# A change to a kernel

A Trainium2 kernel in raw Bass. Each change is traced through the code before it is run; then its result is given, and at the end why.

## The inputs

From the reference program:

~~~python
kernel_name = 'mk_gnn_preln_d4_gnn_r8_5c6352'
~~~

The reference program's inputs, by name, type and shape:

~~~text
x: float32 [3750, 256]
src: int32 [63750]
dst: int32 [63750]
edge_attr_64: float32 [63750, 64]
edge_type_8: int32 [63750]
L0_gnn_conv_weights: float32 [8, 4, 256, 64]
L0_gnn_attn_l: float32 [8, 4, 64]
L0_gnn_attn_r: float32 [8, 4, 64]
L0_gnn_h_bias: float32 [256]
L1_gnn_W: float32 [256, 10]
L1_gnn_bias: float32 [10]
L1_gnn_cluster_emb: float32 [10, 256]
L2_gnn_eps: float32 []
L2_gnn_ee_w1: float32 [64, 256]
L2_gnn_ee_b1: float32 [256]
L2_gnn_ee_w2: float32 [256, 256]
L2_gnn_ee_b2: float32 [256]
L2_gnn_w1: float32 [256, 1024]
L2_gnn_b1: float32 [1024]
L2_gnn_g1: float32 [1024]
L2_gnn_be1: float32 [1024]
L2_gnn_w2: float32 [1024, 1024]
L2_gnn_b2: float32 [1024]
L2_gnn_g2: float32 [1024]
L2_gnn_be2: float32 [1024]
L2_gnn_w3: float32 [1024, 256]
L2_gnn_b3: float32 [256]
L2_gnn_bn_g: float32 [256]
L2_gnn_bn_b: float32 [256]
L3_gnn_gamma: float32 [256]
L3_gnn_beta: float32 [256]
L3_gnn_W_l: float32 [256, 256]
L3_gnn_b_l: float32 [256]
L3_gnn_W_r: float32 [256, 256]
~~~

## The kernel

This version passes the check below. Parts that the changes do not touch are left out, as marked.

~~~python
from contextlib import ExitStack
import concourse.bass as bass
from concourse import mybir
P = 128
F32 = mybir.dt.float32
BF16 = mybir.dt.bfloat16
I32 = mybir.dt.int32
ALU = mybir.AluOpType
ACT = mybir.ActivationFunctionType
AX = mybir.AxisListType.X
DVE = mybir.EngineType.DVE
PE = mybir.EngineType.PE
BIG = 1e30
LN_EPS = 1e-5
class Steps:
    def __init__(self, eng, sem):
        self.eng, self.sem, self.n, self.u, self.per = eng, sem, 0, None, 0
    def __call__(self, ins):
        self.n += 1
        ins.then_inc(self.sem, 1)
        self.eng.wait_ge(self.sem, self.n if self.u is None else self.u * self.per + self.n)
# ... lines 22 to 26 left out
def gnn(nc, x, src, dst, edge_attr, edge_type, conv_w, attn_l, attn_r, h_bias, gcn_w, gcn_b, cluster,
# ... lines 28 to 31 left out
    R, H, _, DH = conv_w.shape
    RH = R * H
    K = gcn_w.shape[1]
    HID = w1.shape[1]
    ED = edge_attr.shape[1]
# ... lines 37 to 42 left out
    T = LB * LT
    IT = T // 10
    IL = IT // 2
# ... lines 46 to 49 left out
    RW = D + H
    NB = 20
    NS = T // NB
    HB_ = H * NB
# ... lines 54 to 59 left out
    NE = T // 4
# ... lines 61 to 64 left out
    key_d = nc.dram_tensor("key_d", (T * P,), F32).ap()
    xb_d = nc.dram_tensor("xb_d", (NPAD, D), F32).ap()
    with ExitStack() as ctx:
        def sb(name, shape, dt=F32):
            return ctx.enter_context(nc.sbuf_tensor(name, shape, dt))
        def sem(name):
            return ctx.enter_context(nc.semaphore(name))
        PS = ctx.enter_context(nc.psum_tensor("PS", [P, 8, 512], F32))
        X = sb("X", [P, NT, D])
        SUMS = sb("SUMS", [P, 5, AW])
        SL = sb("SL", [P, 10, D])
        OHB = sb("OHB", [P, 1280])
        AL = sb("AL", [P, 2048])
        BG = sb("BG", [P, 15872])
        DREL = sb("DREL", [P, T + 5])
        IDXST = sb("IDXST", [P, T], I32)
        IDXS = sb("IDXS", [P, T], I32)
        BASE = sb("BASE", [1, T], I32)
        VAL = sb("VAL", [P, T], BF16)
        IDENT = sb("IDENT", [P, P])
        IOTA = sb("IOTA", [P, P])
        IOTP = sb("IOTP", [P, 2])
        EPSC = sb("EPSC", [P, 1])
        W1A = sb("W1A", [ED + 1, D])
        EW2 = sb("EW2", [P, 2, D])
        GW = sb("GW", [P, 2, K])
        CE = sb("CE", [K, D])
        CW = sb("CW", [P, K])
        GB = sb("GB", [P, K])
        STAT = sb("STAT", [P, 2, 12])
        XST = sb("XST", [P, NT, 6])
        MV = sb("MV", [P, NT, 2])
        RS = sb("RS", [P, NT])
        NBI = sb("NBI", [P, NT])
        DG = sb("DG", [P, NT])
        COL = sb("COL", [P, 16])
        COL8 = sb("COL8", [P, 4, KH])
        SM = sb("SM", [P, 2, 8])
        YM = sb("YM", [P, 2, 8])
# ... lines 104 to 109 stand in the diff
        B2C, B1C, CSUM, CB2, SC2 = COL[:, 0:2], COL[:, 2:4], COL[:, 4:6], COL[:, 6:8], COL[:, 8:9]
        ACF = ACC.rearrange("p a n -> p (a n)")
        HSF = HS.rearrange("p a n -> p (a n)")
        XF = X[:, :, :].rearrange("p t n -> p (t n)")
        SLF = SL[:, :, :].rearrange("p a n -> p (a n)")
        WALL = ACF[:, 0:4096].rearrange("p (c n) -> p c n", c=2)
        ATT = ACF[:, 4096:8192].rearrange("p (i n) -> p i n", i=2)
        STAGE = ACF[:, 4096:4096 + 2 * R * RW].rearrange("p (i r n) -> p i r n", i=2, r=R)
        D80 = ACF[0:HB_, 8256:8256 + NS * P].bitcast(I32).rearrange("p (b e) -> p b e", e=P)
        TF, STF = (HSF[0:LT, 5280 + 512 * i:5792 + 512 * i] for i in range(2))
        RELQ = HSF[0:LT, 6304:6560].bitcast(BF16)
        KFR, KBR, JNR = (HSF[0:1, 5280 + 264 * i:5544 + 264 * i].bitcast(BF16)[:, 0:NS * (NB + 1)]
                         .rearrange("o (b k) -> o b k", b=NS) for i in range(3))
        DI, SI, TI = (SLF[0:LT, 512 * i:512 * i + 512].bitcast(I32) for i in range(3))
        DF, SF = (SLF[0:LT, 1536 + 512 * i:2048 + 512 * i] for i in range(2))
        RELF = SLF[0:LT, 0:512]
        TM = HSF[:, 0:T * R].rearrange("p (t r) -> p t r", r=R)
        OHT = HSF[:, 4000:5280].bitcast(BF16).rearrange("p (h q e) -> p h q e", h=2, q=2)
        ELS = HSF[:, 6560:6560 + NT * RH].rearrange("p (t r) -> p t r", r=RH)
        CONT = SLF[0:HB_, 0:1614].bitcast(BF16)[:, 0:NS * (P + 1)].rearrange("p (b e) -> p b e", b=NS)
        HB = SLF[:, 1664:1664 + D]
        EXT = SLF[:, 1920:1920 + 2 * NB * (H + 1)].rearrange("p (i k c) -> p i k c", i=2, k=NB)
        SEL = SLF[0:HB_, 2120:2504].rearrange("p (c n) -> p c n", c=3)
        ET = XF[:, 0:HB_]
        FS, MX, GX = (XF[0:HB_, 128 + P * i:256 + P * i] for i in range(3))
        ARG, EXS = XF[0:HB_, 512:513 + P], XF[0:HB_, 704:705 + P]
        SFR, SBR, KF4, KB4 = (XF[0:1, 896 + 128 * i:896 + 128 * i + H * (NB + 1)] for i in range(4))
        CFB = XF[0:1, 1408:1408 + 2 * HB_].rearrange("o (i n) -> o i n", i=2)
        FOLLOWS, FOLLOWED, JOINS = (XF[0:1, 1600 + 264 * i:1864 + 264 * i].bitcast(BF16)[:, 0:NS * (NB + 1)]
                                    .rearrange("o (b k) -> o b k", b=NS) for i in range(3))
        SOFT_TILES = 10
# ... lines 141 to 147 stand in the diff
        SOON = CT * IT
        CB = 20
        LEAD = 85
# ... lines 151 to 159 stand in the diff
        SA = BG[:, 2 * NPAD:15872]
        RB = [v.bitcast(BF16).rearrange("p (h e) -> p h e", h=2) for v in (SA[:, 6144:6784], SA[:, 7296:7936])]
        QR = SA[0:1, 6784:6784 + T].bitcast(I32)
        TMP = OHB[:, 0:10 * RH].rearrange("p (h n) -> p h n", h=2)
        ER = SA[:, 2048:2048 + NT * RH]
        ERB = SA[:, 3200:3200 + (NT + 1) * 3 * RH // 2].bitcast(BF16)
        AW_ = SA[:, 3072:3200].rearrange("p (c n) -> p c n", c=2)
        JR, WR, KR, LR = (BG[0:1, 512 * i:512 * i + T + 1] for i in range(4))
        HTR = BG[:, 15360:15872].rearrange("p (i c n) -> p i c n", i=2, c=2)
        HT1 = BG[:, 0:NT * D].rearrange("p (i c n) -> p i c n", i=NT, c=2)
# ... lines 170 to 178 stand in the diff
        OWN3 = BG[0:LT, 11344:11344 + LB * K3 // 2].bitcast(BF16).rearrange("p (b a k) -> p b a k", b=LB, a=3)
        TILE0 = BG[0:LT, 11404:11404 + NT]
        ZOWN = BG[:, 11464:11464 + NT * K].rearrange("p (t k) -> p t k", k=K)
        YS = BG[:, 12300:12300 + NT * K3 // 2].bitcast(BF16).rearrange("p (t a k) -> p t a k", a=3, k=K)
        Y = BG[:, 12800:12800 + NT * K].rearrange("p (t k) -> p t k", k=K)
        Z = BG[:, 13100:13100 + NT * K].rearrange("p (t k) -> p t k", k=K)
        ZM = BG[:, 13400:13400 + NT]
        W1S = BG[:, 0:2048].rearrange("p (c n) -> p c n", c=2)
        BR = [BG[:, 2048:3072], BG[:, 3072:4096]]
        B3R, GNR, BNR = (BG[:, 4096 + D * i:4096 + D * (i + 1)] for i in range(3))
        W2S = BG[:, 4864:13056].rearrange("p (c n) -> p c n", c=KH)
        W3S = BG[:, 13056:15104].rearrange("p (c n) -> p c n", c=KH)
        STRS = [SLF[0:K, 0:20 * P], BG[0:K, 10240:10240 + 10 * P]]
        ZR = AL[:, :].rearrange("p (i n) -> p i n", i=2)
        H1T = SLF[:, 0:2048].rearrange("p (i c n) -> p i c n", i=2, c=KH)
        HIN = OHB[:, 0:512].rearrange("p (i c n) -> p i c n", i=2, c=2)
        H2R = OHB[:, 512:1024].rearrange("p (i n) -> p i n", i=2)
        WRAW = AG[:, 1, 0:1024].rearrange("p (w o n) -> p w o n", w=2, o=2)
        WLR = AG[:, 1, 1024:2048].rearrange("p (w c n) -> p w c n", w=2, c=2)
        BLR = AG[:, 1, 2048:2304]
        GMR, BTR = BG[:, 15104:15360], OHB[:, 1024:1280]
        HR = SLF[:, 2048:2560].rearrange("p (i n) -> p i n", i=2)
        PART = [HS[:, 0, 0:NPAD].bitcast(BF16), HS[:, 1, 0:NPAD].bitcast(BF16), AG[:, 0, 0:NPAD].bitcast(BF16)]
        ZRO = SA[:, 0:AD // 4].bitcast(BF16)
        KEY0, TCOL, MULT0 = SA[:, 1088:1088 + T], SA[:, 4688:4688 + T], SA[:, 5188:5188 + T]
        KEYR = SLF[:, 0:2 * CT * P].rearrange("p (i k n) -> p i k n", i=2, k=CT)
        SAME0 = SLF[:, 2 * CT * P:5 * CT * P // 2].bitcast(BF16).rearrange("p (k n) -> p k n", k=CT)
        IDENTB = IOTA[:, 0:P // 2].bitcast(BF16)
        SG = BG[:, 0:2 * NPAD].rearrange("p (c n) -> p c n", c=2)
        VB = OHB[:, 0:1024].rearrange("p (c n) -> p c n", c=2)
        VBK = OHB[0:K3, 0:512]
        REST = OHB[:, :].rearrange("p (t n) -> p t n", t=5)
        SPLIT3 = BG[:, 2048:13568].bitcast(BF16).rearrange("p (t a n) -> p t a n", t=NT, a=3)
        def slots(*places):
            return [v[:, o:o + 512].bitcast(BF16) for v, o in places]
        AR = [slots(*((BG, 512 * k) for k in range(7))),
              slots(*((AL, 512 * k) for k in range(4)), *((BG, 13568 + 512 * k) for k in range(3))),
              slots(*((SUMS[:, 2, :], 2304 + 512 * k) for k in range(2)), *((AL, 512 * k) for k in range(4)),
                    (SUMS[:, 2, :], 3328))]
        NR = 7
        GROUPS = [(1024 * g, min(1024, 512 + N - 1024 * g)) for g in range(-(-AD // 1024))]
        S = {}
        def s(name):
            if name not in S:
                S[name] = sem(name)
# ... lines 224 to 230 stand in the diff
            "cw_ps", "base_ps", "f0_den", "n1_ps", "own_tp", "f1_tp", "w3_ps"))}
        DVE_MARKS = {n: i + 1 for i, n in enumerate((
            "relq_ready", "prep_ready", "aw_ready", "er_parts", "base_row", "er_all",
            "gat_start", "edge_start", "loop_done", "dg_in", "y_ready", "own_ready", "z_shift",
            "z_soft"))}
        PS_E = PS[0:HB_, 7, 0:P]
        PS_FIRST, PS_LAST = (PS[0:1, 7, 256 + i * H * (NB + 1):256 + (i + 1) * H * (NB + 1)] for i in range(2))
        PS_EX = PS[:, 7, 424:424 + HB_]
        PS_RESC = PS[:, 7, 504:507]
        PS_CARRY = PS[0:HB_, 7, 508:510]
        EDGE_TURN, EDGE_HIDDEN = PS[:, 6, 0:2 * P], PS[:, 6, :]
        PS_DEN = PS[:, 2, 0:NT * H3]
        PS_SUMS1 = [PS[:, i, 0:D] for i in range(2)]
        PS_ROW1 = [PS[:, 3 + i, 0:D] for i in range(2)]
        PS_LOGIT = PS[:, 5, 0:NT * K]
        PS_CB2 = PS[:, 6, 0:2]
        def adj(p, g, t):
            return (p * len(GROUPS) + g) * NT + t
        def adjacency_here(eng, p, g, t):
            n = adj(p, g, t)
            eng.wait_ge(s(f"a_in{n % NR}"), 16 * (n // NR + 1))
            return AR[p][n % NR]
        def mine(eng, ins, name, value):
            ins.then_inc(s(name), 1)
            eng.wait_ge(s(name), value)
        def pairs(eng, step=None, per=0):
            assert NJ % 3 == 0
            first = step.n if step else 0
            with eng.Fori(0, NJ // 3) as w:
                for b in range(3):
                    if step:
                        step.enter(3 * w + b, per)
                    yield 3 * w + b
                    if step:
                        assert step.n - first == per
# ... lines 266 to 268 left out
        def counted_at(n):
            b, k = n // NB, n % NB
            c = SOON + CB * b + k * CB // NB
            new = (k + 1) * CB // NB > k * CB // NB
            return c if new and c < T else None
        def ring(t):
            return SL[:, t % 10, :]
        def bc(ap, shape):
            return ap.broadcast_to(shape)
# ... lines 278 to 281 left out
        def _(sp):
            def load(dst_ap, src_ap, name):
                sp.dma_start(dst_ap, src_ap).then_inc(s(name), 16)
            def row(ap, n):
                return ap.partition_broadcast(n)
            sp.wait_ge(s("edge_pads"), 4)
# ... lines 288 to 293 left out
            for h in range(H):
# ... lines 295 to 301 left out
            sp.wait_ge(s("x_tail_zero"), 1)
            load(X[0:NTAIL, NT - 1, :], x[(NT - 1) * P:N, :], "x_in")
            for c in range(2):
                load(WALL[:, c, :].rearrange("p (r d) -> p r d", r=RH),
                     conv_w.rearrange("r h i d -> i (r h) d")[c * P:(c + 1) * P], "conv_in")
            load(ATT[:, 0, :], row(attn_l.rearrange("r h d -> (r h d)"), P), "conv_in")
            load(ATT[:, 1, :], row(attn_r.rearrange("r h d -> (r h d)"), P), "conv_in")
            with nc.allow_non_contiguous_dma(reason="small weight columns"):
                load(W1A[0:ED, :], ee_w1, "small_in")
                load(W1A[ED:ED + 1, :], ee_b1.rearrange("(o n) -> o n", o=1), "small_in")
                load(EW2[:, :, :], ee_w2.rearrange("(c p) n -> p c n", p=P), "small_in")
                load(GW[:, :, :], gcn_w.rearrange("(c p) n -> p c n", p=P), "small_in")
                load(CE[:, :], cluster, "small_in")
                load(GB[:, :], row(gcn_b, P), "small_in")
                load(B2C, ee_b2.rearrange("(c p) -> p c", p=P), "small_in")
                load(B1C, ee_b1.rearrange("(c p) -> p c", p=P), "small_in")
                load(SC2, eps.partition_broadcast(P), "small_in")
                for c in range(2):
                    load(ZR[:, 0, c * K:(c + 1) * K], cluster.rearrange("k (c p) -> c p k", p=P)[c], "small_in")
                for i, a in enumerate((g1, be1, g2, be2)):
                    load(COL8[:, i, :], a.rearrange("(c p) -> p c", p=P), "small_in")
            sp.wait_ge(s("dve_mark"), DVE_MARKS["relq_ready"])
            load(rel_d.rearrange("(b t e) -> t b e", b=LB, e=P), RELQ.rearrange("t (b e) -> t b e", b=LB), "rel_out")
            load(key_d.rearrange("(b t e) -> t b e", b=LB, e=P), KEYT.rearrange("t (b e) -> t b e", b=LB), "key_out")
            sp.wait_ge(s("n0_tp"), NT)
            load(HB, row(h_bias, P), "hb_in")
            sp.wait_ge(s("rel_out"), 16)
            sp.wait_ge(s("key_out"), 16)
            with sp.Fori(0, IT // 2) as w:
                for b in range(2):
                    u = 2 * w + b
                    for h in range(2):
                        sp.wait_ge(s("oht_ready"), 2 * u + h + 1)
                        load(RB[b][:, h, :], rel_d[bass.ds((10 * u + 5 * h) * P, 5 * P)].partition_broadcast(P),
                             f"rows{b}_in{h}")
                    sp.wait_ge(s("val_ready"), u + 1)
# ... lines 338 to 344 stand in the diff
                load(EA[v % 3][:, 0:n, :], edge_attr[4 * v * P:(4 * v + n) * P, :].rearrange("(k p) f -> p k f", p=P),
# ... lines 346 to 351 stand in the diff
            x_back(0, SOFT_TILES, "x_back0")
            sp.wait_ge(s("dve_mark"), DVE_MARKS["loop_done"])
            x_back(SOFT_TILES, NT, "x_back1")
            def adjacency(p, g, t):
                n, (c0, w) = adj(p, g, t), GROUPS[g]
                if n >= NR:
                    sp.wait_ge(s("a_used"), n - NR + 1)
                load(AR[p][n % NR][:, 0:w], a_d[t * P:(t + 1) * P, c0:c0 + w], f"a_in{n % NR}")
            def adjacency_from(p, first, last):
                for g in range(len(GROUPS)):
                    for t in range(NT):
                        if first <= g * NT + t < last:
                            adjacency(p, g, t)
            every = len(GROUPS) * NT
            for k in range(4):
                sp.wait_ge(a_set[k], 16 * len(range(k, TR, 4)))
            sp.wait_ge(s("dve_mark"), DVE_MARKS["y_ready"])
            adjacency_from(0, 0, every)
            adjacency_from(1, 0, NR)
            sp.wait_ge(s("a_used"), every)
            load(W1S, w1.rearrange("(c p) n -> p c n", p=P), "mlp_in")
            for q in range(NT // 5):
                adjacency_from(1, max(NR, 5 * q - 5), 5 * q)
                sp.wait_ge(s("n2_hr"), 5 * q + 5)
                k = 5 * q % 10
                load(h2_d[5 * q * P:5 * (q + 1) * P, :].rearrange("(t p) d -> p t d", p=P),
                     SL[:, k:k + 5, :], f"h2_out{q % 2}")
            adjacency_from(1, NT - 5, every - NT)
            def w2_rows(c):
                load(W2S[:, c, :], w2[c * P:(c + 1) * P, :], "mlp_late")
            for t in range(NT):
                adjacency(1, len(GROUPS) - 1, t)
                if t == 8 + NR - 1:
                    for v, a in ((BR[0], b1), (BR[1], b2), (B3R, b3), (GNR, bn_g), (BNR, bn_b), (GMR, gamma), (BTR, beta)):
                        load(v, row(a, P), "mlp_bias")
# ... lines 387 to 389 left out
            for c, used in ((5, 24), (6, 26), (7, 29)):
                sp.wait_ge(s("a_used"), 2 * every - NT + used)
                w2_rows(c)
            sp.wait_ge(s("a_used"), 2 * every)
            sp.wait_ge(s("mlp_in"), 16)
            load(W3S, w3.rearrange("(c p) n -> p c n", p=P), "mlp_in")
            for i in range(2):
                sp.wait_ge(s(f"h2_out{i}"), 16 * 3)
            for j in pairs(sp):
                for i in range(2):
                    sp.wait_ge(s(f"h2r_free{i}"), j + 1)
# ... lines 401 to 406 left out
            for i in range(2):
                sp.wait_ge(s(f"m_y{i}"), NJ)
            adjacency_from(2, 3, every)
            for q in range(NT // 5):
                sp.wait_ge(s("o_ready"), 5 * q + 5)
# ... lines 412 to 414 left out
            sp.wait_ge(s("out"), 16 * (NT // 5 + 1))
            for i in range(2):
                sp.wait_ge(s(f"stage_out{i}"), 16 * NJ)
        @block.gpsimd
        def _(pool):
# ... lines 420 to 431 left out
            for t in range(NT):
                pool.dma_start(rows(a_d, t).rearrange("p (a n) -> p a n", a=2),
                               bc(ZRO.unsqueeze(1), [P, 2, AD // 2])).then_inc(s("a_zero"), 16)
            pool.wait_ge(s("n0_tp"), NT)
            step(pool.memset(SEL, 0.0))
            for a in range(3):
                step(pool.affine_select(out=SEL[:, 0, :], in_=SEL[:, 0, :], compare_op=ALU.not_equal, fill=1.0,
                                        base=NB * (a * (H + 1) + 1), pattern=[[-NB, P]], channel_multiplier=1))
# ... lines 440 to 463 left out
            pool.wait_ge(s("dve_mark"), DVE_MARKS["er_all"])
# ... lines 465 to 483 left out
        def _(act):
# ... lines 485 to 516 left out
            act.activation(SUMS[:, :, :].rearrange("p a n -> p (a n)"), bc(EPSC[:, 0:1], [P, 5 * AW]), ACT.Copy,
# ... lines 518 to 521 left out
            def soft_take(b):
                act.wait_ge(s("ex_ps"), b + 1)
                act.activation(EXT[:, b % 2, :, 1:H + 1].rearrange("p k h -> p h k"),
                               PS_EX.rearrange("p (h k) -> p h k", h=H), ACT.Copy).then_inc(s("ex_sb"), 1)
            def edge_turned(v):
# ... lines 527 to 530 left out
                act.activation(EAT[v % 2][0:ED, 0::2, :], turned[0:ED, :, :], ACT.Copy).then_inc(s("ea_t"), 1)
                act.activation(EAT[v % 2][0:ED, 1::2, :], turned[ED:2 * ED, :, :], ACT.Copy).then_inc(s("ea_t"), 1)
            def edge_relu(v, q):
# ... lines 534 to 536 left out
                act.activation(HM[v % 2][:, 2 * q:2 * q + 2, :], EDGE_HIDDEN.rearrange("p (k n) -> p k n", k=2),
# ... lines 538 to 546 left out
            for b in range(NS):
                act.wait_ge(s("ex_sb"), b + 1)
                for k in range(NB):
# ... lines 550 to 552 left out
                    for q in range(H):
# ... lines 554 to 558 left out
                    if k % 4 == 2 and v + 1 < NE:
                        edge_relu(v + 1, 0)
                    if k % 4 == 3 and v + 2 < NE:
# ... lines 562 to 568 left out
            act.wait_ge(s("dve_mark"), DVE_MARKS["dg_in"])
# ... lines 570 to 588 left out
            act.wait_ge(s("dve_mark"), DVE_MARKS["z_shift"])
            act.activation(Z, Z, ACT.Exp).then_inc(s("z_exp"), 1)
            act.wait_ge(s("dve_mark"), DVE_MARKS["z_soft"])
# ... lines 592 to 695 left out
        def _(pe):
            def turn(out_ap, in_ap, k):
                return pe.transpose(out_ap, in_ap, IDENT[0:k, 0:k])
            pe.sem_inc(s("agg_ps"), 20)
            pe.wait_ge(s("const_ready"), 3)
            pe.wait_ge(s("dve_mark"), DVE_MARKS["prep_ready"])
            for bank, a in enumerate((RELF, SF, STF, TF)):
                for b in range(LB):
                    last = turn(PS[:, bank, b * LT:(b + 1) * LT], a[:, b * P:(b + 1) * P], LT)
            for bank, q in ((4, 0), (5, 2)):
                for b in range(LB):
                    last = turn(PS[0:1, bank, b * LT:(b + 1) * LT], QC[:, q, b:b + 1], LT)
            for bank, e in ((6, 0), (7, P - 1)):
                for b in range(LB):
                    last = turn(PS[0:1, bank, b * LT:(b + 1) * LT], DF[:, b * P + e:b * P + e + 1], LT)
            last.then_inc(s("prep_t"), 1)
            pe.wait_ge(s("prep_used"), 1)
            def turn_ring(l, t):
# ... lines 714 to 717 left out
                turn(PS[:, bank, 0:P], ring(t)[:, 0:P], P)
                turn(PS[:, bank, P:D], ring(t)[:, P:D], P).then_inc(s(f"n{l}_tp"), 1)
            pe.wait_ge(s("dve_mark"), DVE_MARKS["aw_ready"])
# ... lines 721 to 751 left out
            pe.wait_ge(s("dve_mark"), DVE_MARKS["base_row"])
            pe.matmul(PS[:, 3, 0:T], ONES[0:1, :], BROW, start=True, stop=True).then_inc(s("pe_mark"), 1)
            halves = 0
            for n in range(4 * NT):
                table_part(n // 4, n % 4)
                if halves * 4 * NT <= n * 2 * IT:
                    u, h = halves // 2, halves % 2
                    if h == 0:
                        _, qs = nc.values_load_multi_w_load_instructions(
                            QR[:, 10 * u:10 * u + 10], engines=[PE], min_val=0, max_val=(NT - 1) * 3 * RH,
                            skip_runtime_bounds_check_because="clamped to the last node tile when it was computed")
                    er_half(u, h, qs)
                    halves += 1
            assert halves == 2 * IT
            def soft_turn(b):
                pe.wait_ge(s("e_in"), b + 1)
                turn(PS_E, ET, P).then_inc(s("e_ps"), 1)
            def soft_ends(b):
                pe.wait_ge(s("m_local"), b + 1)
                ident = IDENT[0:HB_, 0:HB_].rearrange("p (h k) -> p h k", h=H)
                pe.matmul(PS_FIRST.rearrange("o (h k) -> o h k", h=H)[:, :, 0:NB], MX[:, 0:1], ident, is_transpose=True,
                          start=True, stop=True)
                pe.matmul(PS_LAST.rearrange("o (h k) -> o h k", h=H)[:, :, 1:NB + 1], MX[:, P - 1:P], ident,
                          is_transpose=True, start=True, stop=True).then_inc(s("ends_ps"), 1)
            def soft_carry(b):
                pe.wait_ge(s("carry"), b + 1)
                for i in range(2):
                    last = turn(PS_CARRY[:, i:i + 1], CFB[:, i, :], 1)
                last.then_inc(s("carry_ps"), 1)
            def soft_back(b):
                pe.wait_ge(s("e_exp"), b + 1)
                turn(PS_EX, EXS[:, 0:P], HB_)
                pe.matmul(PS_RESC[:, 0:1], SEL[:, 0, :], EXS[:, P:P + 1], start=True, stop=False)
                pe.matmul(PS_RESC[:, 0:1], IDENT[0:1, :], ONES[0:1, 0:1], start=False, stop=True)
                for c in range(1, 3):
                    last = pe.matmul(PS_RESC[:, c:c + 1], SEL[:, c, :], EXS[:, P:P + 1], start=True, stop=True)
                last.then_inc(s("ex_ps"), 1)
# ... lines 789 to 797 stand in the diff
                pe.matmul(at[0:EXW, 0:P], EXB[b % 2][:, k * H3:k * H3 + EXW], OHBF[:, k % 10, :, 1], start=True, stop=True)
                for c in range(2):
                    last = pe.matmul(at[:, (c + 1) * P:(c + 2) * P], RING[:, b % 3, k, c * P:(c + 1) * P],
                                     OH[:, k % 10, :], start=True, stop=True)
                last.then_inc(s("agg_ps"), 1)
            pe.wait_ge(s("sel_ready"), 1)
            def net_turn(v):
                pe.wait_ge(s(f"ea_in{v % 3}"), 16 * (v // 3 + 1) + (16 if v == NE - 1 else 0))
                if v == 1:
                    pe.wait_ge(s("ea_t"), 2)
                if v >= 2:
                    pe.wait_ge(s("hid_ready"), 2 * (v - 1) + 1)
                for k in range(2):
                    last = turn(EDGE_TURN[:, k * P:(k + 1) * P],
                                EA[v % 3][:, 2 * k:2 * k + 2, :].rearrange("p k f -> p (k f)"), P)
                last.then_inc(s("ea_used"), 1)
            def hidden(v, q):
                if v == 0 or q == 1:
                    pe.wait_ge(s("ea_t"), 2 * min(v + 2, NE))
                if v + q >= 1:
                    pe.wait_ge(s("hid_ready"), 2 * v + q)
                for k in range(2):
                    last = pe.matmul(EDGE_HIDDEN[:, k * D:(k + 1) * D], EAT[v % 2][:, 2 * q + k, :], W1A[:, :],
                                     start=True, stop=True)
                last.then_inc(s("hid_ps"), 1)
            def hidden_sum(n):
                v, k = n // 4, n % 4
                if n % 5 == 0:
                    pe.wait_ge(s("oh_ready"), n // 5 + 1)
                if k % 2 == 0:
                    pe.wait_ge(s("hid_ready"), 2 * v + k // 2 + 1)
                pe.wait_ge(s("added"), n + 8)
                for c in range(2):
                    pe.matmul(SUM_AT[n % 3][:, (3 + c) * P:(4 + c) * P], HM[v % 2][:, k, c * P:(c + 1) * P],
                              OH[:, n % 10, :], start=True, stop=True)
            pe.wait_ge(s("dve_mark"), DVE_MARKS["edge_start"])
# ... lines 834 to 853 left out
            for b in range(NS):
                for k in range(NB):
# ... lines 856 to 860 left out
                    if k % 4 == 1 and n // 4 + 2 < NE:
                        net_turn(n // 4 + 2)
                    if k % 2 == 0 and n // 4 + 1 < NE:
                        hidden(n // 4 + 1, k % 4 // 2)
            def weight_sums():
                pe.wait_ge(s("added"), T + 10)
                for t in range(NT):
                    last = turn(PS_DEN[:, H3 * t:H3 * (t + 1)], SUMS[0:H3, 0, t * P:(t + 1) * P], H3)
                last.then_inc(s("pe_mark"), 1)
            def sums_turn(t):
                if t >= 2:
                    pe.wait_ge(s("f0_done"), t - 1)
                for c in range(2):
                    last = turn(PS_SUMS1[t % 2][:, c * P:(c + 1) * P], SUMS[:, c + 1, t * P:(t + 1) * P], P)
                last.then_inc(s("f0_tp"), 1)
            def row_turn(t):
# ... lines 877 to 879 left out
                for c in range(2):
                    last = turn(PS_ROW1[t % 2][:, c * P:(c + 1) * P], ring(t)[:, c * P:(c + 1) * P], P)
# ... lines 882 to 908 left out
            def cluster_turn(t):
                return turn(PS[:, 4 + t // 15, t % 15 * K3:(t % 15 + 1) * K3], ACC[0:K3, 1, t * P:(t + 1) * P], K3)
            pe.wait_ge(s("ys_ready"), 1)
            turned = 0
            for g, (c0, w) in enumerate(GROUPS):
                if g >= 2:
                    pe.wait_ge(s("d_free"), g - 1)
                if g == 2:
                    pe.wait_ge(s("deg_sb"), 8)
                    for b in range(LB):
                        last = turn(PS[0:LT, 7, b * K3:(b + 1) * K3], VBK[:, b * LT:(b + 1) * LT], K3)
# ... lines 920 to 929 left out
                if g == 2:
                    pe.wait_ge(s("dve_mark"), DVE_MARKS["own_ready"])
# ... lines 932 to 943 left out
            pe.wait_ge(s("dve_mark"), DVE_MARKS["z_soft"])
            for q in range(NQ + 1):
                if q < NQ:
                    if q >= 4:
                        pe.wait_ge(s("g1_st"), q - 3)
                    for t in range(4 * q, min(4 * q + 4, NT)):
                        last = turn(PS[0:K, q % 4, (t % 4) * P:(t % 4 + 1) * P], Z[:, t, :], P)
# ... lines 951 to 998 left out
            def turn_hidden(i, j, l):
# ... lines 1000 to 1002 left out
                for c in range(KH):
                    last = turn(PS[:, 4 + 2 * i + c // 4, (c % 4) * P:(c % 4 + 1) * P], ZR[:, i, c * P:(c + 1) * P], P)
# ... lines 1005 to 1033 left out
            for w in range(2):
                pe.wait_ge(s("m_out1"), NJ + 1)
                for c in range(2):
                    for o in range(2):
                        last = turn(PS[:, 6 + w, (2 * c + o) * P:(2 * c + o + 1) * P], WRAW[:, w, o, c * P:(c + 1) * P], P)
# ... lines 1039 to 1087 left out
        def _(dve):
            step = Steps(dve, s("dve_steps"))
            tt, ts, stt, cp = dve.tensor_tensor, dve.tensor_scalar, dve.scalar_tensor_tensor, dve.tensor_copy
# ... lines 1091 to 1102 left out
            step(ts(QC[:, 0, :], v3(DF)[:, :, 0], float(N), None, ALU.min))
            step(cp(QI[:, 0, :], QC[:, 0, :]))
            step(ts(QI[:, 1, :], QI[:, 0, :], 7, 7, ALU.logical_shift_right, ALU.logical_shift_left))
            step(cp(QC[:, 1, :], QI[:, 1, :]))
            step(ts(QC[:, 2, :], QC[:, 1, :], 3.0 * RH / P, None, ALU.mult))
            step(tt(v3(RELF), v3(DF), bc(QC[:, 0, :].unsqueeze(2), [LT, LB, P]), ALU.subtract))
            step(stt(out=KEYT, in0=SF, scalar=4096.0, in1=RELF, op0=ALU.mult, op1=ALU.add))
            tt(v3(RELQ), v3(DF), bc(QC[:, 1, :].unsqueeze(2), [LT, LB, P]), ALU.subtract).then_inc(s("dve_mark"), 1)
            dve.engine_nop().then_inc(s("dve_mark"), 1)
# ... lines 1112 to 1119 left out
            mine(dve, tt(TM, bc(PS[:, 3, 0:T].unsqueeze(2), [P, T, R]), bc(IOTA[:, 0:R].unsqueeze(1), [P, T, R]),
                         ALU.is_equal), "prep_used", 1)
# ... lines 1122 to 1124 left out
            step(tt(JR[:, 1:T], PS[0:1, 6, 1:T], LR[:, 0:T - 1], ALU.is_equal))
            step(tt(WR[:, 0:T], PS[0:1, 6, 0:T], LR[:, 0:T], ALU.is_equal))
            for row, first, to in ((KFR, 0, 1), (KBR, 1, 0)):
                step(tt(KR[:, 0:T], WR[:, 0:T], JR[:, first:first + T], ALU.mult))
                step(dve.memset(row, -BIG))
                step(ts(row[:, :, to:to + NB], b20(KR[:, 0:T]), BIG, -BIG, ALU.mult, ALU.add))
            step(ts(JNR[:, :, 0:NB], b20(JR[:, 0:T]), BIG, -BIG, ALU.mult, ALU.add))
            step(ts(JNR[:, :, NB], b20(JR[:, 1:T + 1])[:, :, NB - 1], BIG, -BIG, ALU.mult, ALU.add))
# ... lines 1133 to 1163 left out
            cp(CSR, bc(CSUM.unsqueeze(2), [P, 2, P])).then_inc(s("dve_mark"), 1)
# ... lines 1165 to 1189 left out
            dve.engine_nop().then_inc(s("dve_mark"), 1)
            cp(BROW, BASE[:, :]).then_inc(s("dve_mark"), 1)
# ... lines 1192 to 1195 left out
            step(ts(MULT0, MULT0, float(N), 512.0, ALU.min, ALU.add))
            step(tt(TCOL, TCOL, MULT0, ALU.subtract))
            step(stt(out=TCOL, in0=DREL[:, 0:T], scalar=0.0, in1=TCOL, op0=ALU.is_equal, op1=ALU.mult))
# ... lines 1199 to 1203 left out
            def dst_one_hot(u, h, b, v):
                dve.wait_ge(s(f"rows{b}_in{h}"), 16 * (1 + h) * (v + 1))
                ts(OHT[:, h, 0, :], RB[b][:, h, :], IOTP[:, 0:1], None, ALU.is_equal)
                mine(dve, ts(OHT[:, h, 1, :], RB[b][:, h, :], IOTP[:, 1:2], None, ALU.is_equal), "oht_ready", 2 * u + h + 5)
            def counts(u, b):
                for k in range(CT):
                    n = bass.ds(CT * u + k, 1)
                    last = ts(SAME0[:, k, :], KEYR[:, b, k, :], KEY0[:, n], 0.0, ALU.is_equal, ALU.add,
# ... lines 1212 to 1216 left out
            def er_step(u, following=None):
# ... lines 1218 to 1226 left out
                step(tt(tm.rearrange("p (k h) -> p k h", h=H), tm.rearrange("p (k h) -> p k h", h=H),
                        bc(TM[:, bass.ds(10 * u, 10), :].rearrange("p k r -> p (k r)").unsqueeze(2), [P, 10 * R, H]),
                        ALU.mult))
                step(dve.tensor_reduce(AL[:, bass.ds(10 * u * H, 10 * H)].rearrange("p (k h) -> p k h", h=H),
                                       tm.rearrange("p (k r h) -> p k h r", k=10, h=H), AX, ALU.add))
# ... lines 1232 to 1236 left out
            tt(X[:, :, :], X[:, :, :], bc(HB.unsqueeze(1), [P, NT, D]), ALU.add).then_inc(s("x_biased"), 1)
# ... lines 1238 to 1241 left out
            with dve.Fori(0, IT // 2 - 1) as w:
# ... lines 1243 to 1245 left out
                step.leave(IT // 2 - 1)
            er_step(IT - 2, (1, IT // 2 - 1))
            er_step(IT - 1)
            dve.wait_ge(s("x_out"), 16)
            cp(KEY, KEY0).then_inc(s("dve_mark"), 1)
            for to, row in ((FOLLOWS, KFR), (FOLLOWED, KBR), (JOINS, JNR)):
                step(cp(to, row))
            for i in range(2):
                step(dve.memset(EAT[i][ED:ED + 1, :, :], 1.0))
            dve.wait_ge(s("dst_in"), 16 * 3 * H)
            step(dve.memset(CONT, 0.0))
            step(tt(CONT[:, :, 1:P], D80[:, :, 1:P], D80[:, :, 0:P - 1], ALU.is_equal))
            ts(CONT, CONT, BIG, -BIG, ALU.mult, ALU.add).then_inc(s("cont_ready"), 1)
# ... lines 1259 to 1262 left out
            step(dve.memset(PS[0:1, 7, 256:256 + 2 * H * (NB + 1)], -BIG))
            dve.sem_inc(s("dve_mark"), 2)
            h3 = lambda a: a.rearrange("o (h k) -> o h k", h=H)
            def soft_in(b):
                dve.wait_ge(rows_in[b % 3], 16 * NB * (b // 3 + 1))
                step(tt(ET.rearrange("p (h k) -> p k h", h=H), RING[:, b % 3, :, D:RW],
                        AL[:, H * NB * b:H * NB * (b + 1)].rearrange("p (k h) -> p k h", h=H), ALU.add))
                stt(out=ET, in0=ET, scalar=0.2, in1=ET, op0=ALU.mult, op1=ALU.max).then_inc(s("e_in"), 1)
                step(cp(h3(KF4), bc(FOLLOWS[:, b:b + 1, :], [1, H, NB + 1])))
                step(cp(h3(KB4), bc(FOLLOWED[:, b:b + 1, :], [1, H, NB + 1])))
# ... lines 1273 to 1280 left out
            def soft_rows(b):
# ... lines 1282 to 1286 left out
                step(tt(h3(CFB[:, 0, :]), h3(SFR)[:, :, 0:NB], bc(JOINS[:, b:b + 1, 0:NB], [1, H, NB]), ALU.add))
                tt(h3(CFB[:, 1, :]), h3(SBR)[:, :, 1:NB + 1], bc(JOINS[:, b:b + 1, 1:NB + 1], [1, H, NB]),
# ... lines 1289 to 1297 left out
            def gat_one_hot(n):
                k = slice(5 * (n % 2), 5 * (n % 2) + 5)
                mine(dve, tt(OH[:, k, :], bc(IOTA[:, :].unsqueeze(1), [P, 5, P]),
                             bc(DREL[:, 5 * n:5 * n + 5].unsqueeze(2), [P, 5, P]), ALU.is_equal), "oh_ready", n + 1)
            def soft_split(b):
                dve.wait_ge(s("ex_sb"), b + 1)
                parts = EXB[b % 2][:, 0:NB * H3].rearrange("p (k a c) -> p k a c", k=NB, a=3)
                step(cp(parts[:, :, 0, :], EXT[:, b % 2, :, :]))
                step(tt(EXR, EXT[:, b % 2, :, :], parts[:, :, 0, :], ALU.subtract))
                step(cp(parts[:, :, 1, :], EXR))
                step(tt(EXR, EXR, parts[:, :, 1, :], ALU.subtract))
                cp(parts[:, :, 2, :], EXR).then_inc(s("ex_split"), 1)
            for v in EXB:
                step(dve.memset(v, 0.0))
            gat_one_hot(0)
            for part in (soft_in, soft_local, soft_rows, soft_shift, soft_split):
                part(0)
            dve.wait_ge(s("acc_zero"), 1)
            dve.sem_inc(s("added"), 10)
            SOFT_DVE = {2: soft_in, 4: soft_local, 7: soft_rows, 10: soft_shift, 18: soft_split}
            for b in range(NS):
                _, base = nc.values_load_multi_w_load_instructions(
                    BASE[:, NB * b:NB * (b + 1)], engines=[DVE], min_val=0, max_val=N,
                    skip_runtime_bounds_check_because="clamped to N when it was computed")
                for k in range(NB):
                    n = NB * b + k
                    if k % 10 == 0:
                        gat_one_hot(n // 5 + 1)
                    if b > 0 and k == 0:
                        dve.wait_ge(s("ex_ps"), b + 1)
                        dve.wait_ge(s("added"), n + 10)
                        c = SUMS[:, 0:3, bass.ds(base[0], 1)]
                        step(tt(c, c, PS_RESC.unsqueeze(2), ALU.mult))
                        if SOON + CB * (b - 1) < TR:
                            v = slice(SOON + CB * (b - 1), min(SOON + CB * b, T))
                            cp(VAL[:, v], MULT[:, v]).then_inc(s("val_batch"), 1)
                    if b + 1 < NS and k in SOFT_DVE:
                        SOFT_DVE[k](b + 1)
                    dve.wait_ge(s("agg_ps"), n + 21)
                    a = SUMS[:, :, bass.ds(base[k], P)]
                    add = tt(a, a, SUM_AT[n % 3].rearrange("p (a n) -> p a n", a=5), ALU.add)
                    add._wait_ge(s("added"), n + 10)
                    c = counted_at(n)
# ... lines 1341 to 1347 stand in the diff
            dve.wait_ge(s("added"), T + 10)
            dve.wait_ge(s("val_batch"), -(-(TR - SOON) // CB))
            dve.sem_inc(s("dve_mark"), 1)
            def bases(first, n):
                _, base = nc.values_load_multi_w_load_instructions(
                    BASE[:, first:first + n], engines=[DVE], min_val=0, max_val=N,
                    skip_runtime_bounds_check_because="clamped to N when it was computed")
                return base
            def first_one_hot(b, q):
                return stt(out=FIRST[:, b, 5 * q * P:5 * (q + 1) * P].rearrange("p (t n) -> p t n", t=5),
                    in0=bc(IOTA[0:LT, :].unsqueeze(1), [LT, 5, P]), scalar=QC[:, 0, b:b + 1],
                    in1=bc(TILE0[:, 5 * q:5 * q + 5].unsqueeze(2), [LT, 5, P]), op0=ALU.subtract, op1=ALU.is_equal)
            def attention_weights():
                dve.wait_ge(s("pe_mark"), PE_MARKS["f0_den"])
                step(dve.tensor_reduce(DEN, PS_DEN.rearrange("p (t a c) -> p t c a", t=NT, a=3), AX, ALU.add))
                step(ts(RDN, DEN[:, :, 1:H + 1], 1e-30, None, ALU.max))
                cp(DG[:, :], DEN[:, :, 0]).then_inc(s("dve_mark"), 1)
                step(dve.reciprocal(RDN, RDN))
            def attention_out(t):
                dve.wait_ge(s("f0_tp"), t + 1)
                for h in range(H):
                    o = slice(h * DH, (h + 1) * DH)
                    last = stt(out=X[:, t, o], in0=PS_SUMS1[t % 2][:, o], scalar=RDN[:, t, h:h + 1], in1=X[:, t, o],
                               op0=ALU.mult, op1=ALU.add)
                last.then_inc(s("f0_done"), 1)
                dve.wait_ge(s("f0_done"), t + 1)
                return dve.bn_stats(XST[:, t, :], X[:, t, :])
            def group_means(g):
                for t in range(GT * g, GT * (g + 1)):
                    last = dve.bn_aggr(MV[:, t, :], XST[:, t, :])
                last.then_inc(s("norm_stats"), 1)
            def group_scale(g):
                v = slice(GT * g, GT * (g + 1))
                dve.wait_ge(s("norm_sqrt"), g + 2)
                step(dve.reciprocal(RS[:, v], RS[:, v]))
                stt(out=NBI[:, v], in0=MV[:, v, 0], scalar=-1.0, in1=RS[:, v], op0=ALU.mult, op1=ALU.mult)\
# ... lines 1384 to 1387 left out
            def home():
                step(ts(TILE0, IOTA[0:LT, 0:NT], -float(P), None, ALU.mult))
# ... lines 1390 to 1410 left out
            def logits_out():
                dve.wait_ge(s("pe_mark"), PE_MARKS["n1_ps"])
                step(tt(Y, PS_LOGIT.rearrange("p (t k) -> p t k", k=K), bc(CW[:, :].unsqueeze(1), [P, NT, K]), ALU.add))
                tt(Y, Y, bc(DG[:, :].unsqueeze(2), [P, NT, K]), ALU.mult).then_inc(s("dve_mark"), 1)
                dve.wait_ge(s("dve_mark"), DVE_MARKS["y_ready"])
                step(tt(CB2, PS_CB2, B2C, ALU.add))
                step(ts(SC2, SC2, 2.0, None, ALU.add))
            def cluster_sums():
                for g, (c0, w) in enumerate(GROUPS):
# ... lines 1420 to 1425 left out
                    if g == 1:
# ... lines 1427 to 1433 left out
                        dve.engine_nop().then_inc(s("dve_mark"), 1)
# ... lines 1435 to 1473 left out
            step(tt(Z, Z, bc(DG[:, :].unsqueeze(2), [P, NT, K]), ALU.mult))
            step(tt(Z, Z, bc(GB[:, :].unsqueeze(1), [P, NT, K]), ALU.add))
            step(dve.tensor_reduce(ZM, Z, AX, ALU.max))
            tt(Z, Z, bc(ZM.unsqueeze(2), [P, NT, K]), ALU.subtract).then_inc(s("dve_mark"), 1)
# ... lines 1478 to 1480 left out
            tt(Z, Z, bc(ZM.unsqueeze(2), [P, NT, K]), ALU.mult).then_inc(s("dve_mark"), 1)
# ... lines 1482 to 1494 left out
            for q in range(NT // 5):
                k = 5 * q % 10
                split_rest(q, 1, SL[:, k:k + 5, :], SPLIT3[:, 5 * q:5 * q + 5, 0, :])
                for t in range(5 * q, 5 * q + 5):
# ... lines 1499 to 1501 left out
                    for c in range(2):
                        last = ts(AG[:, c, t * P:(t + 1) * P], PS[:, 4 + t % 4, c * P:(c + 1) * P], SC2, CB2[:, c:c + 1],
# ... lines 1504 to 1536 left out
            def dense_out(i, j):
# ... lines 1538 to 1547 left out
                step(ts(yr, yr, YM[:, i, 3:4], YM[:, i, 4:5], ALU.mult, ALU.add))
# ... lines 1549 to 1552 left out
            def mean_factor(j):
                a = SUMS[:, 0:1, bass.ds(2 * j * P, 2 * P)]
                step(ts(a, a, 1.0, None, ALU.max))
# ... lines 1556 to 1576 left out
            def rows_affine(p):
                dve.wait_ge(s("l3_a"), 7 * p + 4)
                step(tt(HR, HR, bc(GMR.unsqueeze(1), [P, 2, D]), ALU.mult))
                step(tt(HR, HR, bc(BTR.unsqueeze(1), [P, 2, D]), ALU.add))
                ts(HR, HR, 0.0, None, ALU.max).then_inc(s("l3_d"), 1)
# ... lines 1582 to 1623 left out
            step(tt(X[:, :, :], X[:, :, :], bc(BLR.unsqueeze(1), [P, NT, D]), ALU.add))
# ... lines 1625 to 1628 left out
            def mean_of(q):
                v = slice(5 * q * P, 5 * (q + 1) * P)
                tt(SG[:, :, v], SG[:, :, v], bc(SUMS[:, 0:1, v], [P, 2, 5 * P]), ALU.mult).then_inc(s("o_mean"), 1)
# ... lines 1632 to 1664 left out
~~~

## The check

Each version is built for the chip and then run in the instruction-level simulator with its race detector on. The run must end, and the outputs must be finite and agree with the reference within bounds. A version can fail by a data race, a semaphore race, a deadlock, NaN or inf, wrong values, a read of memory that it has not written, or a refusal by the build. The simulator fills memory that was never written with NaN and refuses most reads of bytes that still belong to an earlier tile.

## Change 1, to the kernel above

~~~diff
--- before.py
+++ after.py
@@ -104,6 +104,7 @@
         QC = sb("QC", [LT, 4, LB])
         QI = sb("QI", [LT, 2, LB], I32)
         ONES = sb("ONES", [P, P])
+        KROWS = sb("KROWS", [P, P])
         ACC, HS = SUMS[:, 0:3, :], SUMS[:, 3:5, :]
         AG = SUMS[:, 1:3, :]
         DEG = SUMS[:, 0, :]
@@ -141,7 +142,7 @@
         H3 = 3 * (H + 1)
         EXW = 65
         EXB = [v.bitcast(BF16) for v in (SLF[:, 1664:1839], BG[:, 15600:15775])]
-        EXR = XF[:, 7528:7528 + NB * (H + 1)].rearrange("p (k c) -> p k c", k=NB)
+        EXR = XF[:, 7296:7296 + NB * (H + 1)].rearrange("p (k c) -> p k c", k=NB)
         DEN = OHB[:, 0:NT * (H + 1)].rearrange("p (t c) -> p t c", t=NT)
         RDN = OHB[:, 1024:1024 + NT * H].rearrange("p (t h) -> p t h", h=H)
         CT = 3
@@ -151,9 +152,11 @@
         NG = 3
         GT = NT // NG
         HOME_LAG = GT + 3
-        KEY, MULT = XF[:, 2560:2560 + T], XF[:, 3060:3060 + T]
+        KEY, MULT = XF[:, 2392:2392 + T], XF[:, 2892:2892 + T]
         KEYT = HSF[0:LT, 6816:7328]
-        SAME = XF[:, 3560:3688].bitcast(BF16).rearrange("p (i n) -> p i n", i=2)
+        SAME = XF[:, 3392:3456].bitcast(BF16)
+        KROW = [XF[:, 7396 + P * i:7396 + P * (i + 1)] for i in range(2)] + [KROWS[:, :]]
+        KROW_IN = [("rows0_in0", IT // 2), ("rows1_in0", IT // 2), ("rows0_in1", IT)]
         BROW = OHB[0:1, 320:320 + T]
         RING = BG[:, 0:3 * NB * RW].rearrange("p (i k n) -> p i k n", i=3, k=NB)
         HT = BG[:, 0:2 * NPAD].rearrange("p (c n) -> p c n", c=2)
@@ -170,9 +173,9 @@
         CSR = AL[:, D:2 * D].rearrange("p (c n) -> p c n", c=2)
         OH = OHB[:, :].rearrange("p (k n) -> p k n", k=10)
         OHBF = OHB[:, :].bitcast(BF16).rearrange("p (k n two) -> p k n two", k=10, two=2)
-        EA = [XF[:, 3688 + 256 * i:3944 + 256 * i].rearrange("p (k n) -> p k n", k=4) for i in range(3)]
-        EAT = [XF[0:ED + 1, 4456 + 512 * i:4968 + 512 * i].rearrange("p (k n) -> p k n", k=4) for i in range(2)]
-        HM = [XF[:, 5480 + 1024 * i:6504 + 1024 * i].rearrange("p (k n) -> p k n", k=4) for i in range(2)]
+        EA = [XF[:, 3456 + 256 * i:3712 + 256 * i].rearrange("p (k n) -> p k n", k=4) for i in range(3)]
+        EAT = [XF[0:ED + 1, 4224 + 512 * i:4736 + 512 * i].rearrange("p (k n) -> p k n", k=4) for i in range(2)]
+        HM = [XF[:, 5248 + 1024 * i:6272 + 1024 * i].rearrange("p (k n) -> p k n", k=4) for i in range(2)]
         FIRST = BG[0:LT, 3584:3584 + LB * NPAD // 2].bitcast(BF16).rearrange("p (b n) -> p b n", b=LB)
         OWN, OWNR = (BG[0:LT, 11264 + LB * K * i:11264 + LB * K * (i + 1)].rearrange("p (b k) -> p b k", b=LB)
                      for i in range(2))
@@ -224,7 +227,6 @@
             return S[name]
         PSF = PS[:, :, :].rearrange("p a n -> p (a n)")
         SUM_AT = [PSF[:, 1024 * i + P:1024 * i + 6 * P] for i in range(3)]
-        KEY_AT = [PSF[:, 1024 * i:1024 * i + P] for i in range(3)]
         a_set = [sem(f"a_set{k}") for k in range(4)]
         rows_in = [sem(f"rows_in{k}") for k in range(3)]
         PE_MARKS = {n: i + 1 for i, n in enumerate((
@@ -338,7 +340,7 @@
                     load(KEYR[:, b, :, :].rearrange("p k n -> p (k n)"),
                          key_d[bass.ds(CT * u * P, CT * P)].partition_broadcast(P), f"rows{b}_in1")
             sp.wait_ge(s("x_out"), 16)
-            for v in range(NE):
+            def edge_rows(v):
                 if v >= 3:
                     sp.wait_ge(s("ea_used"), v - 2)
                 n = min(4, EFULL - 4 * v)
@@ -346,6 +348,19 @@
                      f"ea_in{v % 3}")
                 if n < 4:
                     load(EA[v % 3][0:ETAIL, n, :], edge_attr[EFULL * P:E, :], f"ea_in{v % 3}")
+            def key_row(n):
+                c = counted_at(n)
+                if c is not None:
+                    if n >= 3:
+                        sp.wait_ge(s("added"), 10 + n - 2)
+                    load(KROW[n % 3], key_d[c * P:(c + 1) * P].partition_broadcast(P), KROW_IN[n % 3][0])
+            for v in range(3):
+                edge_rows(v)
+            sp.wait_ge(s("dve_mark"), DVE_MARKS["gat_start"])
+            for n in range(T):
+                key_row(n)
+                if n % 4 == 0 and n // 4 + 3 < NE:
+                    edge_rows(n // 4 + 3)
             def x_back(t0, t1, name):
                 load(X[:, t0:t1, :], xb_d[t0 * P:t1 * P, :].rearrange("(t p) d -> p t d", p=P), name)
             sp.wait_ge(s("ex_ps"), NS)
@@ -789,9 +804,6 @@
             def gat_sum(b, k):
                 n = NB * b + k
                 at = SUM_AT[n % 3]
-                c = counted_at(n)
-                if c is not None:
-                    turn(KEY_AT[n % 3], bc(KEY[:, c:c + 1], [P, P]), P)
                 if k == 0:
                     pe.wait_ge(s("ex_split"), b + 1)
                 pe.wait_ge(s("msg_ready"), n + 1)
@@ -1341,7 +1353,9 @@
                     if c is None:
                         add.then_inc(s("added"), 1)
                     else:
-                        ts(SAME[:, n % 2, :], KEY_AT[n % 3], KEY[:, c:c + 1], 0.0, ALU.is_equal, ALU.add,
+                        rows_sem, before = KROW_IN[n % 3]
+                        dve.wait_ge(s(rows_sem), 16 * (before + n // 3 + 1))
+                        ts(SAME, KROW[n % 3], KEY[:, c:c + 1], 0.0, ALU.is_equal, ALU.add,
                            accum_out=MULT[:, c:c + 1]).then_inc(s("added"), 1)
                     if k % 10 == 6 and n // 5 + 1 < T // 5:
                         gat_one_hot(n // 5 + 1)
~~~

### Trace

1. Hunks, in order.
   - `KROWS` is a new [P, P] F32 tensor, 512 bytes per partition.
   - `EXR` moves to XF 7296.
   - `KEY`, `MULT` and `SAME` move to XF 2392, 2892 and 3392; `SAME` becomes a single buffer.
   - `KROW` is three [P, P] slots: XF 7396, XF 7524 and `KROWS`. `KROW_IN` reuses semaphores `rows0_in0`, `rows1_in0`, `rows0_in1`.
   - `EA`, `EAT`, `HM` move down by 232.
   - `KEY_AT` (PSUM columns 0:128 of banks 0, 2, 4) goes.
   - SP interleaves `key_row(n)` with `edge_rows`, after a wait on `gat_start`.
   - PE loses the key transpose.
   - DVE waits for the row DMA and compares from SBUF.

2. Sizes. `TCOL` at 4688 and `MULT0` at 5188 are T = 500 apart, and `CONT` (3225 bf16 in 1614 words) agrees with NS = 25. So IT = 50 and SOON = 150. NT = 30 follows from the 3750 rows of `x` in tiles of P = 128, H = 4 from `HB_` and `EXR`, so XF has 7680 columns.

3. XF map. `JOINS` ends at 1600 + 3·264 = 2392. `KEY` is 2392–2892, `MULT` 2892–3392, `SAME` 3392–3456 (64 words, 128 bf16). `EA` is 3456–4224, `EAT` 4224–5248, `HM` 5248–7296, `EXR` 7296–7396 (20·5). `KROW` is 7396–7524 and 7524–7652, inside 7680. Nothing in this list overlaps.

4. Does `x_back(0, SOFT_TILES, "x_back0")` hit `KEY`? It writes XF 0–2560, and `KEY` columns c < 168 now lie there. The loop reads `KEY[:, c:c+1]` with c = 150 + n, so only n = 0..17 touch the overlap. SP issues x_back0 after all of `key_row`, whose last wait (n = 349) is added ≥ 357, meaning step 346 is finished. Columns 0..149 have no printed reader after the copy from `KEY0`. `MULT` starts beyond 2560. The overwrite comes after the last use.

5. Are the DMA counts contiguous? CB = NB = 20 gives k·CB//NB = k, so `new` is always true and c = 150 + n; n = 0..349 are all counted. Slot n%3 therefore has received n//3 + 1 loads. The earlier loop gives `rows0_in0` and `rows1_in0` one load each for 25 trips; `rows0_in1` gets a half row and a key block each trip, 50 in all. `KROW_IN` says IT//2, IT//2, IT, equal to those. The waits start at 416, 416, 816. A middle trip, n = 100, uses slot 1 and waits 16·(25+34) = 944. At n = 349, slot 1 waits 16·(25+117) = 2272.

6. Can two DMAs in flight fill one of these counts? The Trainium skill's DMA page warns that two transfers sharing a semaphore can meet a wait early. Load n waits `added` ≥ n + 8. `added` starts at 10 and step m brings it to 11 + m, so n + 8 is step n − 3 done, and that step waited for load n − 3 at its full count. One load per semaphore is outstanding. Earlier loads were met by `dst_one_hot` with 16·(1+h)·(v+1), which covers both loads of h = 1; its calls lie partly in lines left out, but `er_step` needs its one-hots.

7. Slot reuse. The same wait orders the DVE read of n − 3 before load n overwrites the slot. The first loads enter XF after `x_out` and `gat_start`. Before `x_back1`, the last `KROW` loads were waited for by DVE, which then passes `added` T + 10 and marks `loop_done`.

8. Single `SAME`. The next add carries `add._wait_ge(s("added"), n + 10)`; at n + 1 this needs n + 11, which the `ts` of step n produces. So the next `ts`, behind that add, cannot overlap the former write.

9. Deadlock? SP runs key 0, edge 3 (ea_used ≥ 1), key 1, and so on. At n = 4m, `edge_rows(m + 3)` needs ea_used ≥ m + 1, that is `net_turn(m)`, issued at PE step 4m − 7. `net_turn(m + 3)` is at PE step 4m + 5; its load needs key_row(4m), which needs DVE step 4m − 3. That step needs row 4m − 3, already issued, and PE sums of earlier steps. For m = 0 turn 0 needs only edge load 0, issued before the `gat_start` wait. Last, edge 124 is requested at n = 484 and needs turn 121, from PE step 477; by then SP issues no key rows. No cycle appears. PE pre-loop lines are left out.

10. Could `gat_start` depend on SP work now behind it? SP's later items before x_back are key rows and edge loads; the first three edge loads precede the wait. The DVE lines up to `dve.sem_inc(s("dve_mark"), 2)` wait on `x_out`, `dst_in` and earlier items, none issued in the new loop.

11. Values. `key_d` is stored as "(b t e) -> t b e", so tile c holds b·LT + t at c·P, the tile numbering the PE prep transposes use. The broadcast row has key j in column j of every partition, as the transpose of a broadcast `KEY` column gave. `counts` makes the same comparison from `KEYR`. F32 passes unchanged, and SP has waited `key_out` ≥ 16.

12. Operands. The new `ts` reads SBUF F32 with an SBUF pointer scalar and writes bf16 and an accumulator, all starting at partition 0. The removed PE transpose had no wait of its own; the remaining matmuls use `start=True` on columns from 128 upward, never the freed ones.

13. Space. X 30720, SL 10240, OHB 5120, AL 8192, BG 63488 and `SUMS` 20·AW dominate; the rest is about 16.2 KB with `KROWS`. With AW = 3840 the sum is about 211,700 of roughly 212,992; with 3968 it would be about 213,800. AW is in left-out lines, so the total cannot be formed; the growth is 512 bytes.

14. Forecast. No printed line breaks. The riskiest new access is the DMA into `KROW[n % 3]`, closed by `sp.wait_ge(s("added"), 10 + n - 2)` and the exact DVE count. The main residue is the tight SBUF total. A pass is expected.

Verdict before the run: it passes the check (chance of passing: 83 in 100).

### Result

The version passed the check.

## Why change 1 passed

A near version failed with a semaphore race:

~~~text
SemaphoreRace: SP (I-180) increments semaphore 120:rows0_in0 from 400 to 416 and is not ordered after DVE (I-30554)'s wait for it >= 400, which can be met by SP (I-121) (incremented it to 400) and also by this update: on hardware the wait may pass after either.
~~~

From that version to this one:

~~~diff
--- before.py
+++ after.py
@@ -357,4 +357,5 @@
             for v in range(3):
                 edge_rows(v)
+            sp.wait_ge(s("dve_mark"), DVE_MARKS["gat_start"])
             for n in range(T):
                 key_row(n)
~~~

The weakest spot is the reuse of semaphores that already carry counts. `rows0_in0` ends the earlier loop at 16·25 = 400. The last one-hot on it, u = 48 with v = 24, waits for `16 * (1 + h) * (v + 1)` = 400. Then `key_row(0)` raises it to 416.

SP's earlier loop does not order that increment after that wait, nor after the completion of the load that raised the count to 400. Its last `oht_ready` wait is for 2·49 + 1 + 1 = 100, while the one-hot of u = 48, h = 0 itself brings the semaphore to 101. The printed `x_out` wait does not show that DVE has passed that wait either.

The line that keeps it right is `sp.wait_ge(s("dve_mark"), DVE_MARKS["gat_start"])`, mark 7. `cp(KEY, KEY0)` only reaches mark 6; `dve.sem_inc(s("dve_mark"), 2)` passes 7, and DVE issues it after the `er_step` calls and so after the 400 wait.

The near version lacks just this line. Its message names the pair: SP I-180 raising 400 to 416 against DVE I-30554's wait for >= 400, already met by I-121. That both updates can meet one wait is the message's rule. Within the new loop, `10 + n - 2` makes each load follow the DVE step that waited for the previous load on its semaphore.

On a chip. No chip run of this version is shown, and a pass in the simulator leaves that open.

The trace in hindsight. The forecast was right. Steps 5 and 6 hold for the counts: the bases 25, 25, 50, the waits 416, 416, 816 and one load in flight per semaphore all recount. The change-over from old waits to new increments was only half closed: step 6 left it to "er_step needs its one-hots", partly on left-out lines, and step 7 cites `gat_start` just for memory. Step 14 does not name it as the deciding line.

Step 13: "about 16.2 KB with `KROWS`" is false; the small tensors add to about 17,170 bytes. Its 211,700 agrees with that larger figure, but "about 213,800" for AW = 3968 should be about 214,290. AW rested on left-out lines; the result settles that the total fits. Step 9's left-out PE lines are settled for the simulator.

To carry over. When a change reuses a semaphore that already carries a count for new DMA loads, check both the starting count and that the first new increment is ordered after the last old wait on another engine, or after the increments which that wait counted.
